# A change to a kernel

A Trainium2 kernel in raw Bass. Each change is traced through the code before it is run; then its result is given, and at the end why.

## The inputs

From the reference program:

~~~python
kernel_name = 'mk_gnn_resnorm_d2_gnn_r8_8ad2d4'
~~~

The reference program's inputs, by name, type and shape:

~~~text
x: float32 [6250, 256]
src: int32 [200000]
dst: int32 [200000]
edge_weight: float32 [200000]
L0_gnn_W: float32 [256, 256]
L1_gnn_Wp: float32 [256, 20]
L1_gnn_bp: float32 [20]
L1_gnn_gp: float32 [20]
L1_gnn_betap: float32 [20]
L1_gnn_Wk: float32 [400, 256]
L1_gnn_bk: float32 [256]
L1_gnn_gk: float32 [256]
L1_gnn_betak: float32 [256]
L1_gnn_We: float32 [512, 1]
L1_gnn_be: float32 [1]
L1_gnn_Wn: float32 [256, 256]
L1_gnn_bn: float32 [256]
L1_gnn_W_ih: float32 [768, 256]
L1_gnn_W_hh: float32 [768, 256]
L1_gnn_b_ih: float32 [768]
L1_gnn_b_hh: float32 [768]
L1_gnn_g_ln: float32 [256]
L1_gnn_beta_ln: float32 [256]
L1_gnn_Wc: float32 [512, 256]
L1_gnn_bc: float32 [256]
L1_gnn_gc: float32 [256]
L1_gnn_betac: float32 [256]
~~~

## The kernel

This version passes the check below. Parts that the changes do not touch are left out, as marked.

~~~python
from contextlib import ExitStack
import concourse.bass as bass
from concourse import mybir
P = 128
D = 256
K = 20
G = 4
GE = G * P
EPS = 1e-5
FAR = 1 << 24
MSG = D + 1
KA = K + 1
ROW = D + 1 + KA + 1
PS0, NA0 = D + 1, ROW - 1
HC = D + 1
BN = 6
KM = BN * KA
RES = P // BN
QN = RES * BN
SG = 16
ST = SG // G
UN = 4
ROUND = 1.5 * (1 << 23)
TINY = 1e-20
GD = G - 1
ALU = mybir.AluOpType
ACT = mybir.ActivationFunctionType
AX_X = mybir.AxisListType.X
# ... lines 29 to 33 left out
ENG = mybir.EngineType
class Chain:
    def __init__(self, eng, sem):
        self.eng, self.sem, self.done, self.taken = eng, sem, 0, 0
    def __call__(self, ins):
        ins.then_inc(self.sem, 1)
        self.done = self.done + 1
        self.taken += 1
        self.eng.wait_ge(self.sem, self.done)
    def loop(self, start, i, per):
        self.done, self.taken = start + i * per, 0
    def loop_ended(self, start, n, per):
        assert self.taken == per, (self.taken, per)
        self.done = start + n * per
def at(a, i, n=1, step=1):
    if isinstance(i, int):
        return a[:, i * step:i * step + n]
    return a[:, bass.ds(i * step, n)]
def is_zero(i):
    return isinstance(i, int) and i == 0
def rows(a, i, n=P):
    return a[i * P:i * P + n, :] if isinstance(i, int) else a[bass.ds(i * P, n), :]
def gnn_program(nc, io, V, E, EP):
    NT = -(-V // P)
    VL = V - (NT - 1) * P
    NB = NT + NT % 2
    ET = E // EP
    NG = -(-((E + (GE - 1) * NT) // GE) // 4) * 4
    NX = NG + 4
    GP = NX // 4
    NGM = -(-((E + (P - 1) * NT) // P) // (4 * G)) * 4
    NCM = -(-(NGM * G) // P)
    NXM = NCM * P
    SC = 16
    SL = ET // SC
    NBK = -(-V // BN)
    LO = 32
    HI = -(-(NT * P) // (BN * LO))
    BP = HI * LO
    NS = -(-((E + P * NBK) // P) // (SG * UN)) * UN
    TE = NS * SG
    BLK = E // P + 1
    MP = -(-TE // P)
    TM = MP * P
    RB = BP // RES
    TSR, TSC = 96, BP // 96
    WG = 4
    assert BP == TSR * TSC and RB * RES <= BP and NBK <= RB * RES and TE - SG >= (E + P * NBK) // P
    NA = NT * MSG
    MASKW = -(-NB * ET // 4)
    SPARE = max(MASKW, NA + G * MSG)
    assert E == EP * ET and ET == SL * SC and GP <= P and EP <= P and NB <= P
    with ExitStack() as ctx:
        def sb(name, shape, dt=F32):
            return ctx.enter_context(nc.sbuf_tensor(name, shape, dt))
        def sem(name):
            return ctx.enter_context(nc.semaphore(name))
        erec_dram = nc.dram_tensor("erec_dram", [BLK * P, 2], F32).ap()
        tile_dram = nc.dram_tensor("tile_dram", [TM], I32).ap()
        tilef_dram = nc.dram_tensor("tilef_dram", [2, TM], F32).ap()
        first_dram = nc.dram_tensor("first_dram", [2, BP], F32).ap()
        sums_of_dram = nc.dram_tensor("sums_of_dram", [BP * BN], F32).ap()
        m_dram = nc.dram_tensor("m_dram", [NT * P, KA * HC], F32).ap()
        hist_dram = nc.dram_tensor("hist_dram", [(NS - 1) * QN, 2 * MSG], F32).ap()
        rec_dram = nc.dram_tensor("rec_dram", [E + GE, 4], F32).ap()
        slot_dram = nc.dram_tensor("slot_dram", [EP, ET], F32).ap()
        msg_dram = nc.dram_tensor("msg_dram", [E + GE, MSG], F32).ap()
        tab_dram = nc.dram_tensor("tab_dram", [NT * P, ROW], F32).ap()
        x1_dram = nc.dram_tensor("x1_dram", [NT * P, D], F32).ap()
        map_dram = nc.dram_tensor("map_dram", [4, NX], I32).ap()
        left_dram = nc.dram_tensor("left_dram", [2, NX], F32).ap()
        block_map_dram = nc.dram_tensor("block_map_dram", [2, NXM], I32).ap()
        block_left_dram = nc.dram_tensor("block_left_dram", [1, NXM], F32).ap()
        ps = ctx.enter_context(nc.psum_tensor("ps", [P, 8, 512], F32))
# ... lines 108 to 112 left out
            def cut(*shape):
                n = 1
                for s in shape:
                    n *= s
                v = arena[:, used[0]:used[0] + n]
                used[0] += n
                if len(shape) == 2:
                    v = v.rearrange("p (a b) -> p a b", a=shape[0])
                if len(shape) == 3:
                    v = v.rearrange("p (a b c) -> p a b c", a=shape[0], b=shape[1])
                return v
# ... lines 124 to 126 left out
        before = arena_n[:, SPARE:SPARE + P]
# ... lines 128 to 186 left out
        c = cutter(arena_e)
        m_st = c(KA, HC)
        assert KA * HC <= 4 * G * MSG + 4 * NX
        c = cutter(arena_n)
        feat, m_ring = c(UN, SG, ROW), c(SG, HC)
        prods, prods_t = c(2, G * KM), c(2, 4 * P)
        lgm, e1, cm, cb, cx, ex_c = [c(P) for _ in range(6)]
        hrow = arena_n[:, 0:2 * NA]
        c = cutter(arena_e)
        hgb = c(2, SG, MSG + 1)
        ps_k, ps_c = c(MSG), c(MSG)
        c = cutter(arena_e)
# ... lines 199 to 241 left out
        iota_sg = sb("iota_sg", [P, NS])
        betak_b, nbetak_b = (sb(n, [P, D]) for n in ("betak_b", "nbetak_b"))
        gp_b, betap_b = sb("gp_b", [P, K]), sb("betap_b", [P, K])
        st, st_p = sb("st", [P, 16]), sb("st_p", [P, 16])
        junk = sb("junk", [P, 2, HC])
        y_sb, x1_sb = junk[:, 0, 0:D], junk[:, 1, 0:D]
        lgx = sb("lgx", [P, 2, SG])
        mrow, mold = sb("mrow", [P, 2]), sb("mold", [P, 2])
        mgs, mks, dif, fac, fack = (sb(n, [P, 1]) for n in ("mgs", "mks", "dif", "fac", "fack"))
        var, std, rstd = sb("var", [P, 2, SG]), sb("std", [P, 2, SG]), sb("rstd", [P, 2, SG])
        s_in, s_wt, s_w0, s_x = sem("edges_loaded"), sem("weights_loaded"), sem("w0_loaded"), sem("x_loaded")
        pool_steps, dve_steps, act_steps = sem("pool_steps"), sem("dve_steps"), sem("act_steps")
# ... lines 254 to 289 left out
        e_idx, e_oh, e_a, e_t, e_at, e_h, e_sq, e_sd, e_rs, e_hg, e_clip = (sem("e_" + n) for n in (
            "indices", "onehots", "products", "turned", "turned_sbuf", "linear", "squares", "deviation", "rstd",
            "copied", "clipped"))
        e_hga = sem("e_copied_by_scalar")
# ... lines 294 to 308 left out
        f_var, f_std, f_cat, f_ct, f_cts, f_lin, f_out, f_st = (sem("f_" + n) for n in (
            "variance", "deviation", "features", "features_t", "features_t_sbuf", "linear", "result", "stored"))
        def nth(i, head=0):
            return i + 1 + head
        HEAD = 4
        def last_loop(engine, body, before=None, after=None):
            pairs = (NT - 3) // 2
            body(0, 0)
            if before:
                before()
            with engine.Fori(0, pairs) as it:
                if before:
                    before(it)
                for q in range(2):
                    body(it * 2 + (1 + q), 1 - q)
            if after:
                after(pairs)
            for t in range(1 + 2 * pairs, NT):
                body(t, t % 2)
        def is_tile(t):
            return not isinstance(t, int) or 0 <= t < NT
        def tiles_of(engine, tiles, g, n):
            _, v = nc.values_load_multi_w_load_instructions(
                tiles[0:1, bass.ds(g, n)], engines=[engine], min_val=0, max_val=NT - 1,
                skip_runtime_bounds_check_because="the map is clamped to the last tile")
            return v
        def first_rows(firsts, g, n):
            _, v = nc.values_load_multi_w_load_instructions(
                firsts[0:1, bass.ds(g, n)], engines=[ENG.SP], min_val=0, max_val=E,
                skip_runtime_bounds_check_because="the rows are clamped to the edges' number")
            return v
        def rec(u):
            return recq[:, u, :].rearrange("p (j f) -> p j f", f=4)
        def over_nodes(a):
            return a.unsqueeze(2).broadcast_to([P, G, P])
        iota_g = iota[:, :].unsqueeze(1).broadcast_to([P, G, P])
        def grouped(a):
            return a.rearrange("p (j n) -> p j n", j=G)
        def past(engine, sem, n):
            if not isinstance(n, int) or n > 0:
                engine.wait_ge(sem, n)
        def own(a):
            return a[:, 0:4 * (GE // 4 + BN)].rearrange("p (s x) -> p s x", s=ST)[:, :, 0:GE // 4].rearrange(
                "p s (j y) -> p s j y", j=G)[:, :, :, 0:BN]
        def own_rows(a):
            return a.rearrange("p (j y) -> p j y", j=G)[:, :, 0:ST * BN].rearrange("p j (s n) -> p s j n", s=ST)
        def turned_tiles(m):
            return (TE - 1 - m) // MP + 1
        def bank_of(i):
            return 2 if i == SG - 1 else 1 + i % 3
        def last_in_bank(i):
            return {0: 4, 1: 2, 2: 4, SG - 1: 2}.get(i, 3)
        def quad(it, k):
            if isinstance(it, int) and it * UN * ST + k < 0:
                return None
            return it * UN + k // ST, (k // ST) % UN, k % ST
        def earlier(it, main, n):
            g, u, _ = main
            return None if isinstance(it, int) and g < n else (g - n, (u - n) % UN)
        block = ctx.enter_context(nc.Block())
        @block.sync
        def _(sp):
            sp.dma_start(dst_i, io["dst"].rearrange("(p t) -> p t", p=EP)).then_inc(s_in, 16)
            sp.dma_start(next_i[0:EP - 1, :], io["dst"].rearrange("(p t) -> p t", p=EP)[1:EP, 0:1],
                         allow_slow_non_contiguous=True).then_inc(s_in, 16)
            sp.dma_start(src_i, io["src"].rearrange("(p t) -> p t", p=EP)).then_inc(s_in, 16)
            sp.dma_start(w_f, io["edge_weight"].rearrange("(p t) -> p t", p=EP)).then_inc(s_in, 16)
            def map_edge_tiles():
                sp.wait_ge(s_tmap, 1)
                sp.dma_start(tile_dram.rearrange("(p m) -> p m", p=P), trow_i).then_inc(s_mapst, 16)
                for i, m in enumerate((tbk, tnode)):
                    sp.dma_start(tilef_dram[i].rearrange("(p m) -> p m", p=P), m).then_inc(s_mapst, 16)
                for i, m in enumerate((tjunk[0], tend)):
                    sp.dma_start(first_dram[i:i + 1, :], m[0:1, :]).then_inc(s_mapst, 16)
                sp.wait_ge(s_mapst, 48 + 80)
                with nc.allow_non_contiguous_dma("maps turned"):
                    sp.dma_start(tile_bk[:, 0, :], tilef_dram[1, 0:TE].rearrange("(g i) -> i g", i=SG)).then_inc(s_tmapld, 16)
                    for n in range(BN):
                        sp.dma_start(first_sg[n:QN:BN, 0, :],
                                     first_dram[0, 0:RB * RES].rearrange("(m r) -> r m", r=RES)).then_inc(s_tmapld, 16)
                sp.dma_start(last_t[:, 0, :], first_dram[1].rearrange("(p c) -> p c", c=TSC)).then_inc(s_tmapld, 16)
                sp.wait_ge(s_tmapld, 16 * (BN + 2))
            for k in range(2):
                if k == 1:
                    map_edge_tiles()
                sp.wait_ge(s_map, k + 1)
                if k == 0:
                    for i in range(2):
                        sp.dma_start(block_map_dram[i].rearrange("(c p) -> p c", c=NCM), tmap_m[:, i, :],
                                     allow_slow_non_contiguous=True).then_inc(s_mapst, 16)
                    sp.dma_start(block_left_dram[0].rearrange("(c p) -> p c", c=NCM), left_m[:, :],
                                 allow_slow_non_contiguous=True).then_inc(s_mapst, 16)
                    continue
                for i in range(2):
                    sp.dma_start(map_dram[i].rearrange("(c p) -> p c", c=4), tmap_i[0:GP, i, :],
                                 allow_slow_non_contiguous=True).then_inc(s_mapst, 16)
                sp.dma_start(left_dram[0].rearrange("(c p) -> p c", c=4), left_f[0:GP, :],
                             allow_slow_non_contiguous=True).then_inc(s_mapst, 16)
                sp.wait_ge(s_mapst, 176)
                sp.dma_start(tile_of[:, :], map_dram[0:1, :]).then_inc(s_mapld, 16)
            sp.wait_ge(s_tail, 2)
# ... lines 410 to 442 left out
            def load_messages(g, start, u):
                sp.wait_ge(a_sum, nth(g - 4, HEAD))
                sp.dma_start(msgs[:, u].rearrange("p j c -> p (j c)"),
                             msg_dram[bass.ds(start, GE), :].rearrange("(p j) c -> p (j c)", p=P)).then_inc(a_in[u], 16)
# ... lines 447 to 450 left out
            load_messages(NG, first_rows(row_of, NG, 1)[0], 0)
            m_rows = m_dram.rearrange("n (a c) -> (n a) c", c=HC)
            low = 10 * HC
            def store_m(t, node):
                sp.wait_ge(n_ma, 5 * t + 3)
# ... lines 456 to 466 left out
                sp.sem_inc(e_gate, 1)
                sp.dma_start(rows(m_dram, t)[:, low:KA * HC], arena_e[:, low:KA * HC]).then_inc(n_m1, 16)
                if node is not None:
                    store_row(node)
            def store_x1(t):
                sp.wait_ge(n_x1, t + 1)
                sp.sem_inc(e_gate, 1)
                sp.dma_start(rows(x1_dram, t), x1_sb[:, :]).then_inc(n_xst, 16)
            def store_row(t):
                sp.wait_ge(n_row, t + 1)
                sp.sem_inc(e_gate, 1)
                sp.dma_start(rows(tab_dram, t), row).then_inc(n_st, 16)
# ... lines 479 to 489 left out
            def store_sums(g, u):
                sp.wait_ge(e_acc, g + 1)
                sp.sem_inc(e_gate, 1)
                sp.dma_start(hist_dram[bass.ds(g * QN, QN), :], acc[0:QN, u % 2, :]).then_inc(e_hist[u % 2], 16)
            def load_m(it):
                for u in range(UN):
                    _, row_m = nc.values_load_multi_w_load_instructions(
                        m_row[0:1, bass.ds(it * (UN * SG) + u * SG, SG)], engines=[ENG.SP], min_val=0, max_val=KM * (NBK - 1),
                        skip_runtime_bounds_check_because="the buckets are clamped to their number")
                    for s in range(ST):
                        past(sp, e_h, it * (UN * SG) + (u * SG + (s + 1) * G - SG))
                        sp.sem_inc(e_gate, 1)
                        for i in range(s * G, (s + 1) * G):
                            sp.dma_start(m_ring[0:KM, i, :], m_rows[bass.ds(row_m[i], KM), :]).then_inc(e_mld[s], 16)
                    if not is_zero(it) or u == 3:
                        store_sums(it * UN + (u - 3), u - 3)
# ... lines 506 to 526 left out
            def load_x1(t, q):
                sp.dma_start(xf[q], rows(x1_dram, t)).then_inc(f_x, 16)
            def store(t, n=P):
                sp.wait_ge(f_out, nth(t))
                sp.dma_start(rows(io["out"], t, n), outb[0:n, :]).then_inc(f_st, 16)
# ... lines 532 to 534 left out
            def transfers(t, q):
                if is_tile(t + 2):
                    sp.wait_ge(f_cat, nth(t))
                    sp.wait_ge(f_x, 16 * (t + 2))
                    load_x1(t + 2, q)
                if is_tile(t - 1):
                    store(t - 1)
# ... lines 542 to 590 left out
                def node_at(e):
                    return nc.values_load(some_dst[0:1, bass.ds(e, 1)], engines=[ENG.Pool], min_val=0, max_val=V - 1,
                                          skip_runtime_bounds_check_because="a node")
# ... lines 594 to 709 left out
        def _(act):
# ... lines 711 to 739 left out
            def weigh(it):
                for u in range(4):
                    g, q = it * 4 + u, u % 2
                    act.wait_ge(m_oht, nth(g, HEAD))
                    nc.scalar.activation(oh_t[:, q, :], ps[:, q, :], ACT.Copy).then_inc(m_ohts, 1)
                    if not is_zero(it):
                        act.wait_ge(m_out[u], 16 * G * it)
                    for j in range(G):
                        act.wait_ge(m_x, nth(g * 4 + j))
                        nc.scalar.activation(msgs[:, u, j, 0:D], ps[:, 2 + j, 0:D], ACT.Copy,
                                             scale=recq[:, u, 4 * j + 2:4 * j + 3]).then_inc(m_msg, 1)
# ... lines 751 to 753 left out
            def m_part(t, u):
                act.wait_ge(n_m, 10 * t + (u + 1))
                if not is_zero(t):
                    act.wait_ge(n_m0 if u < 5 else n_m1, 16 * t)
                nc.scalar.activation(m_st[:, 2 * u:2 * u + 2, 1:HC], ps[:, 4 + u % 4, :].rearrange("p (h d) -> p h d", h=2),
                                     ACT.Copy).then_inc(n_ma, 1)
            def turned_copies(t):
                act.wait_ge(n_pjt, t + 1)
                nc.scalar.activation(pj_t[:, :], ps[:, 4, 0:P], ACT.Copy).then_inc(n_pjts, 1)
            def sums_rows(t):
                past(act, n_at, t)
                nc.scalar.activation(sums_sb, at(agg_all, t, D, MSG), ACT.Copy).then_inc(n_sums, 1)
            def turned_sums(t):
                act.wait_ge(n_at, t + 1)
                nc.scalar.activation(tr2[:, 0, :], ps[:, 0, 0:D], ACT.Copy).then_inc(n_ats, 1)
            def turned_x1(t):
                act.wait_ge(n_xt, t + 1)
                nc.scalar.activation(tr2[:, 1, :], ps[:, 1, 0:D], ACT.Copy).then_inc(n_xts, 1)
            def x1_deviation(t):
                act.wait_ge(n_var, t + 1)
                nc.scalar.activation(st[:, 8:9], st[:, 7:8], ACT.Sqrt, bias=eps_c[:, :]).then_inc(n_std, 1)
            def pj_deviation(t):
                act.wait_ge(n_pvar, t + 1)
                nc.scalar.activation(st_p[:, 8:9], st_p[:, 7:8], ACT.Sqrt, bias=eps_c[:, :]).then_inc(n_pstd, 1)
# ... lines 778 to 805 left out
            def evacuate(q):
                g, u, s = q
                n = g * ST + s
                act.wait_ge(e_t, n + 1)
                past(act, e_h, (n - 1) * G)
                nc.scalar.activation(prods_t[0:KM, s % 2, :], ps[0:KM, 0, :], ACT.Copy).then_inc(e_at, 1)
            def square(q, j):
                g, u, s = q
                i = s * G + j
                t = g * SG + i
                act.wait_ge(e_h, t + 1)
                past(act, e_sq, t - 1)
                if i == 0:
                    past(act, e_sd, g - 1)
                nc.scalar.activation(junk[:, i % 2, 0:D], ps[:, bank_of(i), 1:HC], ACT.Square, scale=1.0 / 16,
                                     accum_out=var[:, u % 2, i:i + 1]).then_inc(e_sq, 1)
            def copied(q):
                g, u, s = q
                i = s * G + GD
                past(act, e_pk, (g - 2) * SG + (i + 1))
                nc.scalar.activation(hgb[:, u % 2, i, 0:HC], ps[:, bank_of(i), 0:HC], ACT.Copy).then_inc(e_hga, 1)
            def deviations(g, b):
                act.wait_ge(e_sq, (g + 1) * SG)
                past(act, e_rs, g - 1)
                nc.scalar.activation(std[:, b, :], var[:, b, :], ACT.Sqrt, bias=eps_c[:, :]).then_inc(e_sd, 1)
            def exponentials(g, b):
                act.wait_ge(e_mr, g + 1)
                past(act, e_t2, g)
                nc.scalar.activation(e1, ps[:, 6, 0:P], ACT.Exp, scale=-1.0, bias=mrow[:, b:b + 1]).then_inc(e_e1, 1)
            def slot_exponentials(g, b):
                act.wait_ge(e_dif, g + 1)
                nc.scalar.activation(fac[0:QN, :], dif[0:QN, :], ACT.Exp)
                past(act, e_t4, g)
                nc.scalar.activation(ex_c[0:QN, :], ps[0:QN, 6, 0:P], ACT.Exp, scale=-1.0,
                                     bias=mold[0:QN, b:b + 1]).then_inc(e_exc, 1)
            def context_rows(g):
                act.wait_ge(e_pc, (g + 1) * SG)
                past(act, e_k2, g)
                nc.scalar.activation(ps_c, ps[:, 5, 0:MSG], ACT.Copy).then_inc(e_ps, 1)
            def kron_rows(g):
                act.wait_ge(e_pk, (g + 1) * SG)
                past(act, e_k2, g)
                nc.scalar.activation(ps_k, ps[:, 4, 0:MSG], ACT.Copy).then_inc(e_ps, 1)
# ... lines 849 to 882 left out
            for b in range(6):
                act.wait_ge(f_wp, b + 1)
                dst = (wih_t if b < 3 else whh_t)[:, (b % 3) * 512:(b % 3 + 1) * 512]
                nc.scalar.activation(dst, ps[:, b, :], ACT.Copy).then_inc(f_ws, 1)
            def turned(t):
                act.wait_ge(f_t, nth(t))
                nc.scalar.activation(tr4, ps[:, 0, :], ACT.Copy).then_inc(f_ts, 1)
            def sigmoids(t, q):
                act.wait_ge(f_gate, nth(t))
                if not is_zero(t):
                    act.wait_ge(f_cat, nth(t - 1))
                nc.scalar.activation(rz, ps[:, 1 + 4 * q, :], ACT.Sigmoid).then_inc(f_sig, 1)
            def deviation(var, std, i):
                act.wait_ge(var, nth(i))
                nc.scalar.activation(st[:, 8:9], st[:, 7:8], ACT.Sqrt, bias=eps_c[:, :]).then_inc(std, 1)
            def turned_features(t):
                act.wait_ge(f_ct, nth(t))
                past(act, f_lin, t)
                nc.scalar.activation(cat_t, ps[:, 3, :], ACT.Copy).then_inc(f_cts, 1)
# ... lines 902 to 921 left out
        def _(dve):
            step = Chain(dve, dve_steps)
            def move(out, src):
                return nc.vector.tensor_scalar(out, src, 1.0, None, ALU.mult)
            tt, ts, stt = nc.vector.tensor_tensor, nc.vector.tensor_scalar, nc.vector.scalar_tensor_tensor
            step(nc.vector.memset(wt_b[:, NA0 - 1:NA0], 1.0))
            nc.vector.memset(wt_b[:, NA0:ROW], 0.0).then_inc(s_wzero, 1)
# ... lines 929 to 951 left out
                def digits_of(b, q):
                    past(dve, s_hist, b - 1)
                    tt(oh_lo[0:EP, q], at(lo_f, b, SC, SC).unsqueeze(2).broadcast_to([EP, SC, LO]),
                       iota[0:EP, 0:LO].unsqueeze(1).broadcast_to([EP, SC, LO]), ALU.is_equal)
                    tt(oh_hi[0:EP, q], at(hi_f, b, SC, SC).unsqueeze(2).broadcast_to([EP, SC, HI]),
                       iota[0:EP, 0:HI].unsqueeze(1).broadcast_to([EP, SC, HI]), ALU.is_equal).then_inc(s_lo, 1)
# ... lines 958 to 968 left out
            def map_buckets():
# ... lines 970 to 974 left out
                def block_at(out, ahead):
                    step(ts(whole, bend, ahead, None, ALU.add))
                    step(ts(whole, whole, 7, None, ALU.arith_shift_right))
                    return step(nc.vector.tensor_copy(out, whole))
# ... lines 979 to 989 left out
                for m in range(MP):
                    step(ts(tjunk[0], tend, at(tix, m), 0.0, ALU.is_le, ALU.add, accum_out=at(tbk, m)))
                    step(stt(out=tjunk[1], in0=tend, scalar=at(tix, m), in1=short_b, op0=ALU.is_le, op1=ALU.mult,
                             accum_out=at(tblock, m)))
                step(ts(node_of[:, :], tbk, float(BN), None, ALU.mult))
# ... lines 995 to 1001 left out
            def turns(x, k):
                step(ts(x[:, 1], x[:, 0], float(QN - BN) / 2, 1.0 / QN, ALU.subtract, ALU.mult))
                step(ts(x[:, 1], x[:, 1], ROUND, ROUND, ALU.add, ALU.subtract))
                return stt(out=x[:, 0], in0=x[:, 1], scalar=-float(QN), in1=x[:, 0], op0=ALU.mult, op1=ALU.add)
            def map_slots():
                dve.wait_ge(s_tmapld, 16 * (BN + 2))
# ... lines 1008 to 1012 left out
                for m in range(RB):
                    step(stt(out=keep[0:QN, :], in0=iota_sg[0:QN, :], scalar=first_sg[0:QN, 1, m:m + 1], in1=keep[0:QN, :],
                             op0=ALU.is_equal, op1=ALU.add))
                step(ts(keep[0:QN, :], keep[0:QN, :], -1.0, 1.0, ALU.mult, ALU.add))
# ... lines 1017 to 1020 left out
                step(turns(turn6, 1))
                step(stt(out=last_t[:, 1, :], in0=last_t[:, 1, :], scalar=float(QN), in1=turn6[:, 0], op0=ALU.mult, op1=ALU.add))
                tt(sums_of[:, :, :], last_t[:, 1, :].unsqueeze(2).broadcast_to([TSR, TSC, BN]),
                   iota[0:TSR, 0:BN].unsqueeze(1).broadcast_to([TSR, TSC, BN]), ALU.add).then_inc(s_sums, 1)
# ... lines 1025 to 1028 left out
            for k, ids in enumerate((dst_i, src_i)):
# ... lines 1030 to 1043 left out
                step(tt(base[:, :], base[:, :], total[:, 0:NB], ALU.subtract))
                step(stt(out=base[0:EP, :], in0=base[0:EP, :], scalar=-1.0, in1=ps[0:EP, 5, 0:NB],
                         op0=ALU.add, op1=ALU.add))
                size, n, cols = (P, P, NCM) if k == 0 else (GE, GP, 4)
                group_no, tiles_k, left_k = (gidx_m, tmap_m, left_m) if k == 0 else (gidx, tmap_i, left_f)
                cmp_k, weighed_k, sum_k = cmp[0:n, 0:cols], weighed[0:n, 0:cols], tmap_f[0:n, 0:cols]
                step(ts(gsz_i[:, 0, :], total[:, 0:NB], float(size - 1), None, ALU.add))
# ... lines 1051 to 1057 left out
                def over_buckets(a):
                    return a.unsqueeze(1).broadcast_to([n, cols, NB])
                step(stt(out=short, in0=gsz, scalar=-float(size), in1=total[:, 0:NB],
                         op0=ALU.mult, op1=ALU.add))
                step(tt(weighed_k, cmp_k, over_buckets(short[0:n, :]), ALU.mult))
                step(nc.vector.tensor_reduce(sum_k, weighed_k, AX_X, ALU.add))
                step(stt(out=sum_k, in0=group_no[0:n, :], scalar=float(size), in1=sum_k,
                         op0=ALU.mult, op1=ALU.add))
                step(ts(sum_k, sum_k, float(E), None, ALU.min))
# ... lines 1067 to 1071 left out
                step(tt(left_k, left_k, sum_k, ALU.subtract))
                ts(left_k, left_k, float(-P if k == 0 else P), None, ALU.mult).then_inc(s_map, 1)
            held = step.done
            with dve.Fori(0, NB // 2) as it:
# ... lines 1076 to 1122 left out
            step(tt(betak_b[:, :], betak_b[:, :], size, ALU.mult))
            step(ts(nbetak_b[:, :], betak_b[:, :], -1.0, None, ALU.mult))
            step(nc.vector.memset(pj4[:, :, :], 0.0))
            def onehot(out, local):
                return tt(grouped(out), iota_g, over_nodes(local), ALU.is_equal)
            dve.wait_ge(s_rowld, 80)
            def local_nodes(m):
                dve.wait_ge(s_tload[m % 4], 16 * (m // 4 + 1))
                local = block_recs[:, m % 4, :, 1]
                ts(local, local, node_of[:, m:m + 1], None, ALU.subtract).then_inc(s_local, 1)
            def turned_sources(m):
                n = turned_tiles(m)
                dve.wait_ge(s_tturn, m + 1)
                nc.vector.tensor_copy(src_of[:, m:TE:MP], ps[:, 2 + m % 2, 0:n]).then_inc(s_tsrc, 1)
# ... lines 1137 to 1142 left out
            def prepare_messages(it):
                step.loop(held, it, 28)
                for u in range(4):
# ... lines 1146 to 1152 left out
                    local, there = rec(u)[:, :, 1], rec(u)[:, :, 3]
                    step(stt(out=local, in0=at(block_left, g, G, G), scalar=slot_end[:, :], in1=local,
                             op0=ALU.add, op1=ALU.max))
                    step(ts(far[:, :], local, float(P), float(FAR), ALU.is_ge, ALU.mult))
# ... lines 1157 to 1169 left out
            def mask_pads(g, u):
                local = msgs[:, u, :, D]
                step(stt(out=local, in0=slot128[:, :], scalar=at(left, g), in1=local,
                         op0=ALU.subtract, op1=ALU.max))
            mask_pads(0, 0)
# ... lines 1175 to 1191 left out
            def norm_stats(src, out):
                nc.vector.bn_stats(st[:, 0:6], src)
                dve.drain()
                nc.vector.bn_aggr(st[:, 6:8], st[:, 0:6]).then_inc(out, 1)
            def normalize(out, src, deviation, i):
                dve.wait_ge(deviation, i)
                step(nc.vector.reciprocal(st[:, 9:10], st[:, 8:9]))
                return ts(out, src, st[:, 6:7], st[:, 9:10], ALU.subtract, ALU.mult)
            dve.wait_ge(a_add, nth(NG - 1, HEAD))
            dve.wait_ge(s_x, 32)
            step(nc.vector.memset(m_st[:, 0:K, 0:1], 0.0))
            step(nc.vector.tensor_copy(m_st[:, K, 1:HC], bk_b[:, :]))
            dve.wait_ge(s_tmapld, 16 * (BN + 3))
            step(nc.vector.tensor_copy(sums_i[:, :], sums_row[:, 0, :]))
            def m_part(t, u):
                dve.wait_ge(n_m, 10 * t + (u + 1))
                if not is_zero(t):
                    dve.wait_ge(n_m0 if u < 5 else n_m1, 16 * t)
                move(m_st[:, 2 * u:2 * u + 2, 1:HC], ps[:, 4 + u % 4, :].rearrange("p (h d) -> p h d", h=2)).then_inc(n_md, 1)
            def last_row(t, m):
                if not is_zero(m):
                    dve.wait_ge(n_m1, 16 * m)
                move(m_st[:, K, 0:1], st_p[:, 12:13]).then_inc(n_nb, 1)
            def residual(t):
                dve.wait_ge(n_lin, t + 1)
                step(stt(out=y_sb[:, :], in0=ps[:, 2, 0:D], scalar=0.0, in1=at(x_all, t, D, MSG),
                         op0=ALU.max, op1=ALU.add))
                norm_stats(y_sb[:, :], n_var)
            def x1_rows(t):
                if not is_zero(t):
                    dve.wait_ge(n_xst, 16 * t)
                    dve.wait_ge(n_xt, t)
                normalize(x1_sb[:, :], y_sb[:, :], n_std, t + 1).then_inc(n_x1, 1)
            def table_row(t):
                dve.wait_ge(n_tab, t + 1)
                if not is_zero(t):
                    dve.wait_ge(n_st, 16 * t)
                tt(row, ps[:, 3, 0:ROW], wt_b[:, :], ALU.add).then_inc(n_hv, 1)
            def pj_stats(t):
                table_row(t)
                dve.wait_ge(n_hv, t + 1)
                nc.vector.bn_stats(st_p[:, 0:6], row[:, PS0:PS0 + K])
                dve.drain()
                nc.vector.bn_aggr(st_p[:, 6:8], st_p[:, 0:6]).then_inc(n_pvar, 1)
# ... lines 1236 to 1243 left out
                step(ts(pj, pj, st_p[:, 6:7], st_p[:, 9:10], ALU.subtract, ALU.mult))
                step(tt(pj, pj, gp_b[:, :], ALU.mult))
                step(tt(pj, pj, betap_b[:, :], ALU.add))
                if m is not None:
                    dve.wait_ge(n_pjt, m + 1)
                step(ts(pj, pj, 0.0, None, ALU.max))
                nc.vector.tensor_copy(pj4[:, :, 0:K], pj.unsqueeze(1).broadcast_to([P, 4, K])).then_inc(n_row, 1)
            def node_stage(a, t, m):
                if m is not None:
                    last_row(m + 1, m)
                    m_part(m, 1)
                    m_part(m, 3)
                if a is not None:
                    residual(a)
                if t is not None:
                    pj_stats(t)
                if m is not None:
                    m_part(m, 5)
                if a is not None:
                    x1_rows(a)
                if m is not None:
                    m_part(m, 7)
                if t is not None:
                    pj_rows(t, m)
                if m is not None:
                    m_part(m, 9)
            PERN = 9
            node_stage(0, None, None)
            node_stage(1, 0, None)
            held = step.done - PERN
            with dve.Fori(1, NT - 1) as t:
                step.loop(held, t, PERN)
                node_stage(t + 1, t, t - 1)
            step.loop_ended(held, NT - 1, PERN)
            node_stage(None, NT - 1, NT - 2)
            node_stage(None, None, NT - 1)
            dve.wait_ge(n_row, NT)
            dve.wait_ge(n_st, 16 * NT)
            dve.wait_ge(n_xst, 16 * NT)
            step(nc.vector.memset(oh[:, :, :], 0.0))
            step(nc.vector.memset(ohx[:, :, :], 0.0))
            step(nc.vector.memset(lgm, 0.0))
            dve.wait_ge(n_m0, 16 * NT)
            dve.wait_ge(n_m1, 16 * NT)
            step(nc.vector.memset(hgb[:, :, :, HC:HC + 1], 1.0))
            step(nc.vector.memset(mold[:, :], 0.0))
            dve.wait_ge(s_tsrc, MP)
            dve.wait_ge(s_tloc, MP)
            step(nc.vector.memset(acc[:, :, :], 0.0))
            every = arena_r[:, 0:2 * TE].bitcast(I32)
            def take_indices(g, u):
                nc.vector.tensor_copy(idxs[:, u, :], every[:, bass.ds(g * SG, SG)]).then_inc(e_idx, 1)
            def onehots(g, u):
                past(dve, e_pk, (g - 3) * SG)
                tt(own(oh[:, u, :]),
                   local_of[:, bass.ds(g * SG, SG)].rearrange("p (s j) -> p s j", s=ST).unsqueeze(3).broadcast_to([P, ST, G, BN]),
                   iota[:, 0:BN].unsqueeze(1).unsqueeze(1).broadcast_to([P, ST, G, BN]), ALU.is_equal).then_inc(e_oh, 1)
            def products(q, it):
                g, u, s = q
                n = g * ST + s
                dve.wait_ge(e_oh, g + 1)
                dve.wait_ge(e_feat[u % 2][s], it * (32 * G) + 16 * G * (u // 2 + 1))
                past(dve, e_t, n - 1)
                tt(prods[:, s % 2, :].rearrange("p (j n a) -> p j n a", j=G, n=BN),
                   feat[:, u, s * G:(s + 1) * G, PS0:PS0 + KA].unsqueeze(2).broadcast_to([P, G, BN, KA]),
                   oh[:, u, s * P:(s + 1) * P].rearrange("p (j y) -> p j y", j=G)[:, :, s * BN:(s + 1) * BN]
                   .unsqueeze(3).broadcast_to([P, G, BN, KA]), ALU.mult).then_inc(e_a, 1)
            def copied(q, j):
                g, u, s = q
                i = s * G + j
                dve.wait_ge(e_sq, g * SG + (i + 1))
                if j == 0:
                    past(dve, e_pk, (g - 2) * SG + (i + G))
                nc.vector.tensor_copy(hgb[:, u % 2, i, 0:HC], ps[:, bank_of(i), 0:HC]).then_inc(e_hg, 1)
            def all_copied(g):
                dve.wait_ge(e_hg, (g + 1) * (ST * GD))
                dve.wait_ge(e_hga, (g + 1) * ST)
            def logits(g, u):
                all_copied(g)
                step(tt(lgx[:, 0, :], feat[:, u, :, NA0], hgb[:, u % 2, :, 0], ALU.add))
                step(ts(lgx[:, 1, :], lgx[:, 0, :], 0.0, None, ALU.min))
                past(dve, e_t1, g)
                tt(own_rows(lgm), lgx[:, 1, :].rearrange("p (s j) -> p s j", s=ST).unsqueeze(3).broadcast_to([P, ST, G, BN]),
                   own(oh[:, u, :]), ALU.mult).then_inc(e_x, 1)
            def row_max(g, u):
                dve.wait_ge(e_t1, g + 1)
                nc.vector.tensor_reduce(mrow[:, u % 2:u % 2 + 1], ps[:, 6, 0:P], AX_X, ALU.min).then_inc(e_mr, 1)
            def weighted_onehots(g, u):
                dve.wait_ge(e_t2, g + 1)
                past(dve, e_pc, (g - 1) * SG)
                tt(own(ohx[:, u % 2, :]), own_rows(ps[:, 7, 0:P]), own(oh[:, u, :]), ALU.mult).then_inc(e_ohx, 1)
                dve.wait_ge(e_mr, g + 1)
                past(dve, e_t3, g)
                ts(cm[:, 0:QN], iota[:, 0:QN], at(slot_of, g), mrow[:, u % 2:u % 2 + 1],
                   ALU.is_equal, ALU.mult).then_inc(e_cm, 1)
            def slot_max(g, u):
                dve.wait_ge(e_t3, g + 1)
                new, old = mold[0:QN, u % 2:u % 2 + 1], mold[0:QN, 1 - u % 2:2 - u % 2]
                step(nc.vector.tensor_reduce(mgs[0:QN, :], ps[0:QN, 6, 0:P], AX_X, ALU.min))
                step(tt(mks[0:QN, :], old, at(keep[0:QN, :], g), ALU.mult))
                step(tt(new, mks[0:QN, :], mgs[0:QN, :], ALU.min))
                tt(dif[0:QN, :], new, mks[0:QN, :], ALU.subtract).then_inc(e_dif, 1)
            def slot_weights(g):
                past(dve, e_k2, g)
                step(ts(cb[:, 0:QN], iota[:, 0:QN], at(slot_of, g), None, ALU.is_equal))
                dve.wait_ge(e_exc, g + 1)
                step(tt(fack[0:QN, :], fac[0:QN, :], at(keep[0:QN, :], g), ALU.mult))
                dve.wait_ge(e_t4, g + 1)
                stt(out=cx[:, 0:QN], in0=iota[:, 0:QN], scalar=at(slot_of, g), in1=ps[:, 7, 0:QN],
                    op0=ALU.is_equal, op1=ALU.mult).then_inc(e_cx, 1)
            def add_slots(g, b, rounds):
                dve.wait_ge(e_k2, g + 1)
                past(dve, e_hist[b], rounds * 16)
                past(dve, e_acc, g)
                step(stt(out=acc[0:QN, b, 0:MSG], in0=acc[0:QN, 1 - b, 0:MSG], scalar=at(keep[0:QN, :], g),
                         in1=ps[0:QN, 6, P:P + MSG], op0=ALU.mult, op1=ALU.add))
                stt(out=acc[0:QN, b, MSG:2 * MSG], in0=acc[0:QN, 1 - b, MSG:2 * MSG], scalar=fack[0:QN, :],
                    in1=ps[0:QN, 7, P:P + MSG], op0=ALU.mult, op1=ALU.add).then_inc(e_acc, 1)
            def clipped(g, u, s):
                if s == 0:
                    dve.wait_ge(e_rs, g + 1)
                    all_copied(g)
                for j in range(G):
                    i = s * G + j
                    h = hgb[:, u % 2, i, 1:HC]
                    stt(out=h, in0=h, scalar=rstd[:, u % 2, i:i + 1], in1=nbetak_b[:, :],
                        op0=ALU.mult, op1=ALU.max).then_inc(e_clip, 1)
            def reciprocals(g, u):
                dve.wait_ge(e_sd, g + 1)
                past(dve, e_clip, (g - 1) * SG)
                nc.vector.reciprocal(rstd[:, u % 2, :], std[:, u % 2, :]).then_inc(e_rs, 1)
            def edge_stages(it):
                for k in range(UN * ST):
                    here, main = quad(it, k), quad(it, k - 2)
                    if here[2] == 0:
                        take_indices(here[0] + 3, (here[1] + 3) % UN)
                        onehots(here[0], here[1])
                    if main is None:
                        products(here, it)
                        continue
                    g, u, s = main
                    one, two, three = (earlier(it, main, n) for n in (1, 2, 3))
                    copied(main, 0)
                    copied(main, 1)
                    if s == 0 and three is not None:
                        add_slots(three[0], three[1] % 2, it * 2 + (u - 3) // 2)
                    if s == 1 and two is not None:
                        slot_max(*two)
                    if s == 2 and one is not None:
                        row_max(*one)
                    products(here, it)
                    copied(main, 2)
                    if s == 3 and one is not None:
                        weighted_onehots(*one)
                    if s == 2 and two is not None:
                        slot_weights(two[0])
                    if one is not None:
                        if s == 0:
                            reciprocals(*one)
                        clipped(*one, s)
                    if s == 0 and one is not None:
                        logits(*one)
            take_indices(0, 0)
            take_indices(1, 1)
            take_indices(2, 2)
            edge_stages(0)
            held = step.done
            PERE = UN * 8
            with dve.Fori(1, NS // UN) as it:
                step.loop(held - PERE, it, PERE)
                edge_stages(it)
            step.loop_ended(held - PERE, NS // UN, PERE)
            last = NS - 2
            row_max(last, last % UN)
            slot_weights(last - 1)
# ... lines 1419 to 1433 left out
            def last_norm(out, src, var, std, i):
                norm_stats(src, var)
                return normalize(out, src, std, nth(i))
            def sums_at(t, lo):
                return hrow[:, 2 * MSG * t + lo:2 * MSG * t + lo + MSG] if isinstance(t, int) else \
                    hrow[:, bass.ds(t * (2 * MSG) + lo, MSG)]
            def context_of(t, q):
                att = sums_at(t, MSG)
                dve.wait_ge(f_h[q], t * 8 + (16 - 8 * q))
                step(ts(st[:, 10:11], att[:, D:MSG], 1e-30, None, ALU.max))
                step(nc.vector.reciprocal(st[:, 11:12], st[:, 10:11]))
                if not is_zero(t):
                    dve.wait_ge(f_t, nth(t - 1))
                ts(ctx_f, att[:, 0:D], st[:, 11:12], 0.0, ALU.mult, ALU.max).then_inc(f_pre, 1)
            def features(t, q):
# ... lines 1449 to 1454 left out
                if not is_zero(t):
                    dve.wait_ge(f_ct, nth(t - 1))
                step(stt(out=cat[:, D:2 * D], in0=betak_b[:, :], scalar=ksum[:, D:MSG], in1=ksum[:, 0:D],
                         op0=ALU.mult, op1=ALU.add))
                dve.wait_ge(f_tanh, nth(t))
# ... lines 1460 to 1466 left out
            def result(t, q):
                dve.wait_ge(f_lin, nth(t))
                step(last_norm(ya, ps[:, 4 + 3 * q, 0:D], f_var2, f_std2, t * 2))
                step(tt(ya, ya, gc_b, ALU.mult))
                step(tt(ya, ya, bc_b, ALU.add))
                step(stt(out=yb, in0=ya, scalar=0.0, in1=xr[q], op0=ALU.max, op1=ALU.add))
                if not is_zero(t):
                    dve.wait_ge(f_st, 16 * t)
                last_norm(outb, yb, f_var2, f_std2, t * 2 + 1).then_inc(f_out, 1)
            def last_stage(t, q):
                features(t, q)
                if is_tile(t + 2):
                    context_of(t + 2, q)
                if is_tile(t - 1):
                    result(t - 1, 1 - q)
            PER2 = 18
            start = [0]
            def enter(it=None):
                if it is None:
                    start[0] = step.done
                else:
                    step.loop(start[0], it, 2 * PER2)
            context_of(0, 0)
# ... lines 1490 to 1493 left out
        def _(pe):
            mm = nc.tensor.matmul
            def turn(out, src):
                return nc.tensor.transpose(out, src, ident[:, :])
# ... lines 1498 to 1500 left out
            def total_buckets(k):
                pe.wait_ge(s_counted, NB * (k + 1))
                pe.wait_ge(s_map, k)
                mm(ps[:, 4, 0:NB], ones[0:EP, :], cnt[0:EP, :], start=True, stop=True)
                mm(ps[0:EP, 5, 0:NB], before[0:EP, 0:EP], cnt[0:EP, :], start=True, stop=True).then_inc(s_totals, 1)
            def count_digits(b, q, first=False, last=False):
                pe.wait_ge(s_lo, b + 1)
                for c in range(4):
                    ins = mm(ps[:, 6, 0:4 * HI], oh_lo[0:EP, q, 4 * c:4 * c + 4, :].rearrange("p c l -> p (c l)"),
                             oh_hi[0:EP, q, 4 * c:4 * c + 4, :].rearrange("p c l -> p (c l)"),
                             start=(first and c == 0), stop=(last and c == 3))
                ins.then_inc(s_hist, 1)
# ... lines 1513 to 1531 left out
            def add_product(b, q, first=False, last=False):
                pe.wait_ge(s_prod, nth(b))
                for i in range(-(-ET // 512)):
                    n = min(512, ET - 512 * i)
                    ins = mm(ps[0:EP, i, 0:n], ident[0:EP, 0:EP], prod[q][:, i * 512:i * 512 + n],
                             start=first, stop=last)
                ins.then_inc(s_psum, 1)
# ... lines 1539 to 1592 left out
            def m_part(t, u):
                lo = 32 * (u % 4)
                if u >= 4:
                    pe.wait_ge(n_md if u % 2 else n_ma, 5 * t + ((u - 4) // 2 + 1))
                else:
                    past(pe, n_md if u % 2 else n_ma, 5 * t)
                mm(ps[:, 4 + u % 4, :], pj_t[lo:lo + K, :], wk[lo:lo + K, u // 4, :, :].rearrange("p h d -> p (h d)"),
                   start=True, stop=True).then_inc(n_m, 1)
            def turn_copies(t):
                pe.wait_ge(n_row, t + 1)
                past(pe, n_ma, 5 * t)
                past(pe, n_md, 5 * t)
                turn(ps[:, 4, 0:P], pj4[:, :, :].rearrange("p i k -> p (i k)")).then_inc(n_pjt, 1)
            def turn_sums(t):
                pe.wait_ge(n_sums, t + 1)
                past(pe, n_ats, t)
                for c in range(2):
                    ins = turn(ps[:, 0, c * P:(c + 1) * P], sums_sb[:, c * P:(c + 1) * P])
                ins.then_inc(n_at, 1)
            def turn_x1(t):
                pe.wait_ge(n_x1, t + 1)
                past(pe, n_xts, t)
                for c in range(2):
                    ins = turn(ps[:, 1, c * P:(c + 1) * P], x1_sb[:, c * P:(c + 1) * P])
                ins.then_inc(n_xt, 1)
            def sums_linear(t):
                pe.wait_ge(n_ats, t + 1)
                past(pe, n_var, t)
                for c in range(2):
                    ins = mm(ps[:, 2, 0:D], tr2[:, 0, c * P:(c + 1) * P], w0_t[:, c * D:(c + 1) * D],
                             start=(c == 0), stop=(c == 1))
                ins.then_inc(n_lin, 1)
            def table_products(t):
                pe.wait_ge(n_xts, t + 1)
                past(pe, n_hv, t)
                for c in range(2):
                    ins = mm(ps[:, 3, 0:ROW], tr2[:, 1, c * P:(c + 1) * P], wt[:, c, :],
                             start=(c == 0), stop=(c == 1))
                ins.then_inc(n_tab, 1)
# ... lines 1632 to 1655 left out
            def turn_products(q):
                g, u, s = q
                n = g * ST + s
                pe.wait_ge(e_a, n + 1)
                past(pe, e_at, n)
                for j in range(G):
                    ins = turn(ps[0:KM, 0, j * P:(j + 1) * P], prods[:, s % 2, j * KM:(j + 1) * KM])
                ins.then_inc(e_t, 1)
            def linear(q, j):
# ... lines 1665 to 1671 left out
                if r < GD:
                    past(pe, e_hg, g * (ST * GD) + (quads * GD + r + 1))
                else:
                    past(pe, e_hga, g * ST + (quads + 1))
                mm(ps[:, bank_of(i), 0:HC], prods_t[0:KM, s % 2, j * P:(j + 1) * P], m_ring[0:KM, i, :],
                   start=True, stop=True).then_inc(e_h, 1)
            def sum_kron(g, u, s):
                if s == 0:
                    past(pe, e_ps, 2 * g - 1)
                for j in range(G):
                    i = s * G + j
                    pe.wait_ge(e_clip, g * SG + (i + 1))
                    mm(ps[32 * j:32 * (j + 1), 4, 0:MSG], oh[:, u, 32 * i:32 * (i + 1)], hgb[:, u % 2, i, 1:1 + MSG],
                       start=(s == 0), stop=(s == ST - 1)).then_inc(e_pk, 1)
            def sum_context(g, u, s):
                if s == 0:
                    pe.wait_ge(e_ohx, g + 1)
                    past(pe, e_ps, 2 * g)
                for j in range(G):
                    i = s * G + j
                    mm(ps[32 * j:32 * (j + 1), 5, 0:MSG], ohx[:, u % 2, 32 * i:32 * (i + 1)], feat[:, u, i, 0:MSG],
                       start=(s == 0), stop=(s == ST - 1)).then_inc(e_pc, 1)
            def turn_logits(g):
                pe.wait_ge(e_x, g + 1)
                past(pe, e_exc, g)
                turn(ps[:, 6, 0:P], lgm).then_inc(e_t1, 1)
            def turn_exponentials(g):
                pe.wait_ge(e_e1, g + 1)
                past(pe, e_cx, g)
                turn(ps[:, 7, 0:P], e1).then_inc(e_t2, 1)
            def turn_slot_logits(g):
                pe.wait_ge(e_cm, g + 1)
                past(pe, e_acc, g)
                turn(ps[0:QN, 6, 0:P], cm[:, 0:QN]).then_inc(e_t3, 1)
            def turn_slot_exponentials(g):
                pe.wait_ge(e_exc, g + 1)
                past(pe, e_acc, g)
                nc.tensor.transpose(ps[:, 7, 0:QN], ex_c[0:QN, :], ident[0:QN, 0:QN]).then_inc(e_t4, 1)
            def sum_slots(g, next_too):
                if next_too:
                    pe.wait_ge(e_e1, g + 2)
                    pe.wait_ge(e_ohx, g + 2)
                pe.wait_ge(e_cx, g + 1)
                pe.wait_ge(e_ps, 2 * g + 2)
                mm(ps[0:QN, 6, P:P + MSG], cb[:, 0:QN], ps_k, start=True, stop=True)
                mm(ps[0:QN, 7, P:P + MSG], cx[:, 0:QN], ps_c, start=True, stop=True).then_inc(e_k2, 1)
# ... lines 1718 to 1782 left out
            def turn_inputs(t, q):
                pe.wait_ge(f_pre, nth(t))
                pe.wait_ge(f_x, 16 * (t + 1))
                past(pe, f_ts, t)
                for c in range(2):
                    turn(ps[:, 0, c * P:(c + 1) * P], ctx_f[:, c * P:(c + 1) * P])
                for c in range(2):
                    ins = turn(ps[:, 0, (2 + c) * P:(3 + c) * P], xf[q][:, c * P:(c + 1) * P])
                ins.then_inc(f_t, 1)
# ... lines 1792 to 1805 left out
            def turn_features(t):
                pe.wait_ge(f_cat, nth(t))
                past(pe, f_cts, t)
                for c in range(4):
                    ins = turn(ps[:, 3, c * P:(c + 1) * P], cat[:, c * P:(c + 1) * P])
                ins.then_inc(f_ct, 1)
            def final_products(t, q):
                pe.wait_ge(f_cts, nth(t))
                out = ps[:, 4 + 3 * q, 0:D]
                mm(out, ones[0:1, :], bcr_r[0:1, :], start=True, stop=False)
                for c in range(4):
                    ins = mm(out, cat_t[:, c * P:(c + 1) * P], wc[:, c, :], start=False, stop=(c == 3))
                ins.then_inc(f_lin, 1)
            def last_products(t, q):
                if is_tile(t + 1):
                    turn_inputs(t + 1, 1 - q)
                if is_tile(t - 1):
                    final_products(t - 1, 1 - q)
                if is_tile(t + 1):
                    gate_products(t + 1, 1 - q)
                turn_features(t)
# ... lines 1827 to 1830 left out
INPUTS = ["x", "src", "dst", "edge_weight", "L0_gnn_W"] + ["L1_gnn_" + n for n in (
    "Wp", "bp", "gp", "betap", "Wk", "bk", "gk", "betak", "We", "be", "Wn", "bn", "W_ih", "W_hh", "b_ih", "b_hh",
    "g_ln", "beta_ln", "Wc", "bc", "gc", "betac")]
def kernel(**inputs):
# ... lines 1835 to 1840 left out
    for name in INPUTS:
        a = _np.ascontiguousarray(inputs[name])
        arrays["in_" + name] = a
        io[name] = nc.dram_tensor("in_" + name, a.shape, _mybir.dt.from_np(a.dtype), kind="ExternalInput").ap()
    V, E = inputs["x"].shape[0], inputs["src"].shape[0]
    io["out"] = nc.dram_tensor("out", (V, D), F32, kind="ExternalOutput").ap()
# ... lines 1847 to 1850 left out
~~~

## The check

Each version is built for the chip and then run in the instruction-level simulator with its race detector on. The run must end, and the outputs must be finite and agree with the reference within bounds. A version can fail by a data race, a semaphore race, a deadlock, NaN or inf, wrong values, a read of memory that it has not written, or a refusal by the build. The simulator fills memory that was never written with NaN and refuses most reads of bytes that still belong to an earlier tile.

## Change 1, to the kernel above

~~~diff
--- before.py
+++ after.py
@@ -355,9 +355,9 @@
         def turned_tiles(m):
             return (TE - 1 - m) // MP + 1
         def bank_of(i):
-            return 2 if i == SG - 1 else 1 + i % 3
+            return 1 + i % 2
         def last_in_bank(i):
-            return {0: 4, 1: 2, 2: 4, SG - 1: 2}.get(i, 3)
+            return 2
         def quad(it, k):
             if isinstance(it, int) and it * UN * ST + k < 0:
                 return None
@@ -1290,6 +1290,8 @@
             dve.wait_ge(s_tsrc, MP)
             dve.wait_ge(s_tloc, MP)
             step(nc.vector.memset(acc[:, :, :], 0.0))
+            floor = ps[:, 3, 0:D]
+            step(nc.vector.tensor_copy(floor, nbetak_b[:, :]))
             every = arena_r[:, 0:2 * TE].bitcast(I32)
             def take_indices(g, u):
                 nc.vector.tensor_copy(idxs[:, u, :], every[:, bass.ds(g * SG, SG)]).then_inc(e_idx, 1)
@@ -1366,7 +1368,7 @@
                 for j in range(G):
                     i = s * G + j
                     h = hgb[:, u % 2, i, 1:HC]
-                    stt(out=h, in0=h, scalar=rstd[:, u % 2, i:i + 1], in1=nbetak_b[:, :],
+                    stt(out=h, in0=h, scalar=rstd[:, u % 2, i:i + 1], in1=floor,
                         op0=ALU.mult, op1=ALU.max).then_inc(e_clip, 1)
             def reciprocals(g, u):
                 dve.wait_ge(e_sd, g + 1)
~~~

### Trace

1. Hunks in order.
- Hunk 1: `bank_of(i)` becomes `1 + i % 2`, so linear products use PSUM banks 1 and 2 instead of 1, 2, 3. `last_in_bank` becomes 2 for every i; it feeds the PE wait in `linear`.
- Hunk 2: the Vector engine copies `nbetak_b` [128, 256] to `floor = ps[:, 3, 0:D]`, 1 KiB of bank 3, through `step`.
- Hunk 3: `clipped` reads `floor` as `in1` instead of the SBUF tensor.

2. Is distance 2 right for each i in 0..15? i=2 is bank 1 and follows i=0; i=15 is bank 2 and follows i=13. Across a group, i=0 (bank 1) follows 14 and i=1 (bank 2) follows 15. SG is even, so parity survives the wrap. The old table agrees with the old map: i=0 followed 12 (4), i=1 followed 15 (2), i=2 followed 14 (4), i=15 followed 13 (2). The distance is exact.

3. Which waits result? The lines of `linear` that form `quads` and `r` are left out; the printed part waits `e_hg` at `g*12 + quads*3 + r + 1`, or `e_hga` at `g*4 + quads + 1`. For the predecessor of i=0, index -2, quad -1 and r=2 give `g*12`: all Vector copies of the previous group, 14 being the last. For i=1, index -1 with r=3 gives `g*4`, ACT's copy of 15. For i=6 the predecessor is 4: `12g+4`, the copy j=0 of quad 1. At g=0, i=0 and 1, `past` drops the zero count. The old i=0 gave `12g-3+1`, the copy of 12, so the form fits.

4. Does a copy's count cover the ACT square of the same bank? `copied` on the Vector engine waits `e_sq` at `g*SG + (i+1)`. For j=3 the square and copy are both on ACT, a strict FIFO queue by the Trainium skill's PSUM page, and the copy carries the increment. PE writing i never shares a bank with readers of i-1, so no collision follows.

5. Can less slack deadlock? Within a quad, `linear(main,2)` needs copy 0 and `linear(main,3)` copy 1; the Vector engine issues both before `add_slots`, `slot_max`, `row_max` or `products`. The new early need is `linear(next,0)` on `copied(main,2)`, which sits behind those. Formerly i=5, 9, 13 (j=1) needed 2, 6, 10, the same copies. So for these copies the need moves by one product. `products(here)` with n=main+2 waits `e_t` at main+1, meaning that quad main is turned, which precedes its linears. ACT's copy of j=3 is now needed at next j=1; formerly i=6, 10, 14 needed it at j=2, and i=1 already needed 15. A cycle would need PE work, placed behind the blocked linear, that the awaited copy waits for, directly or through another engine. That PE order, and ACT's, are left out; no printed line shows a cycle.

6. Is bank 3 free at the copy? `table_products` writes it, but the Vector engine reads it itself in `table_row` and waits for `n_row` NT. `turned_sources` uses `2 + m % 2`, and `s_tsrc` at MP is awaited before the copy. In the printed edge functions banks 0 (turned products), 4, 5 (sums), 6 and 7 (logits) are used, and 1 and 2 by the linears. Nothing printed overwrites 3.

7. When is bank 3 next written? The final stage has weights through `ps[:, b, :]`, b<6, and `turn_features`. The last `sum_kron` waits on `e_clip` for each i, so PE passes it only after every `clipped` read has completed. PE work placed after it is ordered; the placement of the weight turns is left out, but the old linears also held bank 3 until nearly that point.

8. Is the operand legal? `in0=h` is SBUF, `in1=floor` is PSUM fp32, and the scalar is a pointer. The PSUM page allows one PSUM tensor input and 4-byte Vector writes. Both shapes are [128, 256]. `nbetak_b` is written under `step` long before, and the copy is awaited by `step` too. Vector writes do not depend on the written bits.

9. Does the extra `step` shift the loop counts? It precedes `edge_stages(0)`; `held = step.done` is taken later and PERE counts only one trip's steps. The assertion still sees `UN * 8`. That closes.

10. Weighing: no fault is found. The riskiest access is the `floor` read in bank 3, closed by `n_tab` in `table_row` and by `s_tsrc` before it, and by `e_clip` in `sum_kron` after it. The remaining doubt is a deadlock through the unseen PE and ACT order with two banks. The forecast is a pass.

Verdict before the run: it passes the check (chance of passing: 83 in 100).

### Result

The version passed the check. It also gave the right result on a Trainium2 chip.

## Why change 1 passed

A near version failed with a data race:

~~~text
PsumBankConflict: PSUM bank conflict (core 0): PE WRITE(ps) and the earlier DVE READ(ps) both use PSUM bank 4, partitions 0-31, and nothing orders them: the earlier instruction is DVE instruction #6789 and engine PE is only synchronized with DVE instructions through #6783.
[cut]
~~~

From that version to this one:

~~~diff
--- before.py
+++ after.py
@@ -356,7 +356,7 @@
             return (TE - 1 - m) // MP + 1
         def bank_of(i):
-            return 2 if i == SG - 1 else 1 + i % 3
+            return 1 + i % 2
         def last_in_bank(i):
-            return {0: 4, 1: 2, 2: 4, SG - 1: 2}.get(i, 3)
+            return 2
         def quad(it, k):
             if isinstance(it, int) and it * UN * ST + k < 0:
@@ -1291,6 +1291,6 @@
             dve.wait_ge(s_tloc, MP)
             step(nc.vector.memset(acc[:, :, :], 0.0))
-            floor = ps[:, 4:6, HC:HC + P]
-            step(nc.vector.tensor_copy(floor, nbetak_b[:, :].rearrange("p (a c) -> p a c", a=2)))
+            floor = ps[:, 3, 0:D]
+            step(nc.vector.tensor_copy(floor, nbetak_b[:, :]))
             every = arena_r[:, 0:2 * TE].bitcast(I32)
             def take_indices(g, u):
@@ -1368,5 +1368,5 @@
                 for j in range(G):
                     i = s * G + j
-                    h = hgb[:, u % 2, i, 1:HC].rearrange("p (a c) -> p a c", a=2)
+                    h = hgb[:, u % 2, i, 1:HC]
                     stt(out=h, in0=h, scalar=rstd[:, u % 2, i:i + 1], in1=floor,
                         op0=ALU.mult, op1=ALU.max).then_inc(e_clip, 1)
~~~

`clipped` now reads `floor` from PSUM once per edge column, all through the edge loop. The easiest break is a PE write into the same bank while such a read runs. `floor = ps[:, 3, 0:D]` is safe because `return 1 + i % 2` takes bank 3 away from `linear`. The printed edge functions then write only banks 0, 1, 2, 4, 5, 6 and 7. The distance of 2 in `last_in_bank` matches that map, also across a group, since SG is 16.

The near version kept three banks for the linears and put `floor` in `ps[:, 4:6, HC:HC + P]`. Those columns are disjoint from the sums in `0:MSG`, but they share their banks. `sum_kron` waits only for `g * SG + (i + 1)` clips, then writes bank 4 while later clips still read it. The message reports a PE write against DVE read #6789 in bank 4, partitions 0-31, with PE synchronized only through #6783. The pair is likely the j=0 product of `sum_kron` (`ps[32 * j:32 * (j + 1), 4, 0:MSG]`) and a later `clipped` read.

The rule comes from the PSUM page and the message: two engines must be ordered per bank and quadrant, whatever the columns.

The trace in hindsight. The forecast was right. Step 6 decided it, with steps 2 to 4: bank 3 has no printed writer in the edge loop, and the two-bank waits cover every reader. Recounted: old distances 4, 2, 4 and 2 for i = 0, 1, 2, 15; new counts 12g, 4g and 12g+4 for i = 0, 1, 6; old i=0 count 12g-2. Step 10 names the waits at the two ends of `floor`'s life, while the protection inside the loop is the new `bank_of`. Steps 3, 5 and 7 leaned on left-out lines: the rest of `linear`, the PE and ACT order, and the placement of the weight turns. The pass settles the deadlock doubt and the reuse of bank 3 for the check, and the chip's right result agrees.

To carry over. When a constant read by the Vector engine moves into PSUM, check every other engine's accesses to that whole bank during its life, not only its columns. If a bank is freed for it by shrinking a rotation, recount the reuse distance, including the wrap between groups.
